# A change to a kernel

A Trainium2 kernel in raw Bass. Each change is traced through the code before it is run; then its result is given, and at the end why.

## The inputs

From the reference program:

~~~python
kernel_name = 'mk_xattn_ffn_d1_seqx_r8_822f3d'
~~~

The reference program's inputs, by name, type and shape:

~~~text
x: float32 [16, 128, 256]
ctx_2048: float32 [16, 128, 256]
L0_xattn_ssm_kernel: float32 [16, 256]
L0_xattn_D: float32 [16]
L0_ffn_w_gate: float32 [256, 8]
L0_ffn_W1: float32 [8, 256, 128]
L0_ffn_b1: float32 [8, 128]
L0_ffn_W2: float32 [8, 128, 256]
L0_ffn_b2: float32 [8, 256]
~~~

## The kernel

This version passes the check below.

~~~python
from contextlib import ExitStack
import concourse.bass as bass
from concourse import mybir
B, HD, L = 16, 128, 256
H, DH = 16, 8
E, I = 8, 128
P = 128
GB = 4
G = B // GB
NC = L // P
CB = NC * GB
TOK = GB * P
ND = DH // 2 + 1
NPAIR = ND * DH
W = DH + ND - 1
HS = 2
STEPS = H // HS
HALF = H // 2
RING = 4
ZW = 72
EPS = 1e-5
EULER = 2.718281828459045
def block_kernel(nc, x, k_src, toep_src, d_src, wgate, w1, b1t, w2, b2, out):
    F32 = mybir.dt.float32
    F32R = mybir.dt.float32r
    ALU = mybir.AluOpType
    ACT = mybir.ActivationFunctionType
    AX = mybir.AxisListType.X
    ctx = ExitStack()
    with ctx:
        def sb(name, shape, dt=F32):
            return ctx.enter_context(nc.sbuf_tensor(name, shape, dt))
        def pb(name):
            return ctx.enter_context(nc.psum_tensor(name, [P, 512], F32))
        def sem(name):
            return ctx.enter_context(nc.semaphore(name))
        toep = sb("toep", [P, H, L])
        w1h = sb("w1h", [P, NC, E, I], F32R)
        w1l = sb("w1l", [P, NC, E, I], F32R)
        w2h = sb("w2h", [P, E, L], F32R)
        w2l = sb("w2l", [P, E, L], F32R)
        wg_sb = sb("wg_sb", [P, NC, E])
        wgh = sb("wgh", [P, NC, E], F32R)
        wgl = sb("wgl", [P, NC, E], F32R)
        b1_sb = sb("b1_sb", [P, E])
        b2_sb = sb("b2_sb", [2 * E, L])
        b2h = sb("b2h", [2 * E, L], F32R)
        b2l = sb("b2l", [2 * E, L], F32R)
        d_sb = sb("d_sb", [P, H])
        ident = sb("ident", [P, P])
        ones = sb("ones", [P, P])
        rank_sb = sb("rank_sb", [P, GB, E])
        half = sb("half", [P, GB])
        euler = sb("euler", [P, GB])
        pick = sb("pick", [2 * E, E, P])
        pickr = sb("pickr", [2 * E, E, P], F32R)
        x_sb = sb("x_sb", [P, B, L])
        xn = sb("xn", [P, GB, L])
        kx = sb("kx", [P, H, NC, GB, W])
        qx = sb("qx", [P, H, NC, GB, W])
        kv = sb("kv", [P, RING, HS, CB * NPAIR])
        z = sb("z", [P, RING, HS, CB, ZW])
        o_sb = sb("o_sb", [P, CB, HD])
        st1 = sb("st1", [P, GB, 6])
        mo1 = sb("mo1", [P, 7, GB])
        rs1 = sb("rs1", [P, GB])
        sh1 = sb("sh1", [P, GB])
        st2 = sb("st2", [P, GB, 6])
        mo2 = sb("mo2", [P, 7, GB])
        rs2 = sb("rs2", [P, GB])
        sh2 = sb("sh2", [P, GB])
        xn2 = sb("xn2", [P, GB, L])
        xh = sb("xh", [P, NC, TOK], F32R)
        xl = sb("xl", [P, NC, TOK], F32R)
        lT = sb("lT", [E, TOK])
        lmax = sb("lmax", [P, GB])
        lsub = sb("lsub", [P, GB, E])
        lexp = sb("lexp", [P, GB, E])
        lsum = sb("lsum", [P, GB])
        lrec = sb("lrec", [P, GB])
        rest = sb("rest", [P, GB, E])
        second = sb("second", [P, GB])
        exp2 = sb("exp2", [P, GB])
        raw2 = sb("raw2", [P, GB])
        eq = sb("eq", [P, GB, E])
        eqr = sb("eqr", [P, GB, E])
        first = sb("first", [P, GB])
        tdif = sb("tdif", [P, GB])
        texp = sb("texp", [P, GB])
        tden = sb("tden", [P, GB])
        tw = sb("tw", [P, GB, 2])
        oh1 = sb("oh1", [P, GB, E])
        oh2 = sb("oh2", [P, GB, E])
        oh1w = sb("oh1w", [P, GB, E])
        oh2w = sb("oh2w", [P, GB, E])
        comb = sb("comb", [P, GB, E])
        combh = sb("combh", [P, GB, E], F32R)
        comb2 = sb("comb2", [P, GB, 2 * E])
        cT = sb("cT", [2 * E, TOK], F32R)
        hg = sb("hg", [P, RING, TOK])
        hw = sb("hw", [P, RING, TOK])
        hh = sb("hh", [P, E, TOK], F32R)
        hl = sb("hl", [P, E, TOK], F32R)
        diag = hg[:].rearrange("p r (q l) -> p (r q) l", l=P)
        w1_raw = hw[:].rearrange("p r (e i) -> p (r e) i", i=I).rearrange("p (c e) i -> p c e i", c=NC)
        w2_raw = hg[:].rearrange("p r (e l) -> p (r e) l", l=L)
        y_ps = [pb(f"y_ps{i}") for i in range(2)]
        m1_ps = [pb(f"m1_ps{i}") for i in range(2)]
        ob_ps = [pb(f"ob_ps{i}") for i in range(2)]
        tr_ps = [pb(f"tr_ps{i}") for i in range(2)]
        down_ps = m1_ps + ob_ps
        last_ps = y_ps + tr_ps
        x0_in = sem("x0_in")
        x_in = sem("x_in")
        kx_in = [sem(f"kx_in{i}") for i in range(2)]
        toep_in = [sem(f"toep_in{i}") for i in range(4)]
        d_in = sem("d_in")
        w_in = sem("w_in")
        stored = sem("stored")
        fill_ok = sem("fill_ok")
        consts = sem("consts")
        diag_ok = sem("diag_ok")
        toep_ok = sem("toep_ok")
        high_ok = sem("high_ok")
        low_ok = sem("low_ok")
        pick_ok = sem("pick_ok")
        moments1 = sem("moments1")
        rstd1 = sem("rstd1")
        shift1 = sem("shift1")
        xn_ok = sem("xn_ok")
        xnT_ps = sem("xnT_ps")
        qx_ok = [sem(f"qx_ok{i}") for i in range(2)]
        kv_ok = sem("kv_ok")
        y_ok = sem("y_ok")
        z_ok = sem("z_ok")
        fold1 = sem("fold1")
        fold2 = sem("fold2")
        fold3 = sem("fold3")
        o_ok = sem("o_ok")
        oT_ps = sem("oT_ps")
        x2_ok = sem("x2_ok")
        moments2 = sem("moments2")
        rstd2 = sem("rstd2")
        shift2 = sem("shift2")
        xn2_ok = sem("xn2_ok")
        x2T_ps = sem("x2T_ps")
        xh_ok = sem("xh_ok")
        xl_ok = sem("xl_ok")
        lT_ps = sem("lT_ps")
        lT_ok = sem("lT_ok")
        logit_ps = sem("logit_ps")
        route = sem("route")
        lexp_ok = sem("lexp_ok")
        exp2_ok = sem("exp2_ok")
        texp_ok = sem("texp_ok")
        cT_ps = sem("cT_ps")
        cT_ok = sem("cT_ok")
        m1_ok = sem("m1_ok")
        gelu_ok = sem("gelu_ok")
        cb_ok = sem("cb_ok")
        hw_ok = sem("hw_ok")
        hh_ok = sem("hh_ok")
        hl_ok = sem("hl_ok")
        hl2_ok = sem("hl2_ok")
        m2_ok = sem("m2_ok")
        out_ok = sem("out_ok")
        MOMENTS = 5
        PARTS = 4
        LOW_POOL = 5
        ROUTE_MAX, ROUTE_SECOND, ROUTE_PAIR = 2, 8, 16
        ROUTE = 25
        def after(eng, s, value):
            if not isinstance(value, int) or value > 0:
                eng.wait_ge(s, value)
        def batches(g, first, n):
            return bass.ds(g * GB + first, n)
        toep_rows = H // len(toep_in)
        block = ctx.enter_context(nc.Block())
        @block.sync
        def _(sp):
            def load_k(g, i):
                hs = slice(i * HALF, (i + 1) * HALF)
                src = k_src[bass.ds(g, 1), :, hs].rearrange("g p h n -> p (g h) n")
                sp.dma_start(kx[:, hs].rearrange("p h c b w -> p h (c b w)"), src).then_inc(kx_in[i], 16)
            def next_k(g):
                for i in range(2):
                    sp.wait_ge(kv_ok, g * STEPS + (i + 1) * (STEPS // 2))
                    load_k(g + 1, i)
            def store(n):
                for t in range(GB):
                    sp.wait_ge(out_ok, n * GB + t + 1)
                    sp.dma_start(out[batches(n, t, 1)].rearrange("b p l -> p b l"),
                                 x_sb[:, batches(n, t, 1), :]).then_inc(stored, 16)
            sp.dma_start(d_sb[:], d_src).then_inc(d_in, 16)
            sp.dma_start(x_sb[:, 0:GB, :], x[0:GB].rearrange("b p l -> p b l")).then_inc(x0_in, 16)
            load_k(0, 0)
            for i, s in enumerate(toep_in):
                h0 = i * toep_rows
                sp.dma_start(toep[:, h0:h0 + toep_rows, :], toep_src[:, h0:h0 + toep_rows, :]).then_inc(s, 16)
                if i == 0:
                    load_k(0, 1)
            sp.dma_start(x_sb[:, GB:B, :], x[GB:B].rearrange("b p l -> p b l")).then_inc(x_in, 16)
            for c in range(NC):
                sp.dma_start(w1_raw[:, c], w1[:, c * P:(c + 1) * P].rearrange("e p i -> p e i")).then_inc(w_in, 16)
            sp.wait_ge(toep_ok, len(toep_in))
            sp.dma_start(w2_raw[:], w2.rearrange("e i l -> i e l")).then_inc(w_in, 16)
            sp.dma_start(wg_sb[:], wgate.rearrange("(c p) e -> p c e", p=P)).then_inc(w_in, 16)
            sp.dma_start(b1_sb[:], b1t).then_inc(w_in, 16)
            sp.dma_start(b2_sb[0:E, :], b2).then_inc(w_in, 16)
            sp.dma_start(b2_sb[E:2 * E, :], b2).then_inc(w_in, 16)
            next_k(0)
            with nc.sync.Fori(1, G - 1) as g:
                next_k(g)
                store(g - 1)
            store(G - 2)
            store(G - 1)
            sp.wait_ge(stored, 16 * B)
        WEIGHTS = 7 * 16
        @block.tensor
        def _(pe):
            def product(o, parts, start, stop):
                (ah, al), (bh, bl) = parts
                nc.tensor.matmul(o, ah, bh, start=start, stop=False)
                nc.tensor.matmul(o, ah, bl, start=False, stop=False)
                return nc.tensor.matmul(o, al, bh, start=False, stop=stop)
            def inputs_T(n):
                after(pe, lT_ok, n - 1)
                after(pe, cT_ok, n - 1)
                pe.wait_ge(xn_ok, (n + 1) * GB)
                for c in range(NC):
                    for b in range(GB):
                        t = nc.tensor.transpose(tr_ps[c][:, b * P:(b + 1) * P],
                                                xn[:, b, c * P:(c + 1) * P], ident[:])
                    t.then_inc(xnT_ps, 1)
            def convolve(g, s, first=False):
                pe.wait_ge(kv_ok, g * STEPS + s + 1)
                for hh in range(HS):
                    h = s * HS + hh
                    if first and h % toep_rows == 0:
                        pe.wait_ge(toep_ok, h // toep_rows + 1)
                    after(pe, z_ok, g * H + h - 1)
                    yp, k = y_ps[h % 2], kv[:, s % RING, hh, :]
                    n = GB * NPAIR
                    nc.tensor.matmul(yp[:, 0:2 * n], toep[:, h, 0:P], k, start=True, stop=False)
                    nc.tensor.matmul(yp[:, n:2 * n], toep[:, h, P:2 * P], k[:, 0:n],
                                     start=False, stop=True).then_inc(y_ok, 1)
            def up(n, e):
                if e >= 2:
                    pe.wait_ge(gelu_ok, n * E + e - 1)
                else:
                    after(pe, out_ok, (n - 1) * GB + e + 1)
                for c in range(NC):
                    t = product(m1_ps[e % 2][:], ((w1h[:, c, e, :], w1l[:, c, e, :]), (xh[:, c, :], xl[:, c, :])),
                                c == 0, c == NC - 1)
                t.then_inc(m1_ok, 1)
            def combine_T(n):
                pe.wait_ge(route, (n + 1) * ROUTE)
                for t in range(GB):
                    last = nc.tensor.transpose(tr_ps[1][0:2 * E, t * P:(t + 1) * P], comb2[:, t, :], ident[:])
                last.then_inc(cT_ps, 1)
            def spread(n, e):
                if e == 0:
                    pe.wait_ge(cT_ok, n + 1)
                if e >= 2:
                    pe.wait_ge(hw_ok, n * E + e - 1)
                else:
                    after(pe, out_ok, n * GB + e - 1)
                nc.tensor.matmul(ob_ps[e % 2][:], pickr[:, e, :], cT[:], start=True, stop=True).then_inc(cb_ok, 1)
            def outputs(n, t, experts, last=False):
                if experts[0] == 0:
                    if last:
                        if t == 0:
                            pe.wait_ge(z_ok, (n + 1) * H)
                    elif t < 2:
                        pe.wait_ge(gelu_ok, n * E + 7 + t)
                    else:
                        pe.wait_ge(hw_ok, n * E + 5 + t)
                o = (last_ps if last else down_ps)[t][:, 0:L]
                tok = slice(t * P, (t + 1) * P)
                for e in experts:
                    if t == 0 and e < LOW_POOL:
                        pe.wait_ge(hl_ok, n * LOW_POOL + e + 1)
                    elif t == 0:
                        pe.wait_ge(hl2_ok, n * (E - LOW_POOL) + e - LOW_POOL + 1)
                    product(o, ((hh[:, e, tok], hl[:, e, tok]), (w2h[:, e, :], w2l[:, e, :])), e == 0, False)
                if experts[-1] == E - 1:
                    nc.tensor.matmul(o, cT[:, tok], b2h[:], start=False, stop=False)
                    nc.tensor.matmul(o, cT[:, tok], b2l[:], start=False, stop=True).then_inc(m2_ok, 1)
            def down(n, experts, last=False):
                for t in range(GB):
                    outputs(n, t, experts, last)
            def attention_T(g, nxt):
                pe.wait_ge(o_ok, (g + 1) * STEPS)
                for p in range(2):
                    if p == 0 and nxt:
                        pe.wait_ge(qx_ok[1], (g + 2) * NC)
                    for bb in range(2):
                        for c in range(NC):
                            t = nc.tensor.transpose(tr_ps[p][:, bb * L + c * P:bb * L + (c + 1) * P],
                                                    o_sb[:, c * GB + 2 * p + bb, :], ident[:])
                    t.then_inc(oT_ps, 1)
            def normed_T(g):
                pe.wait_ge(xn2_ok, (g + 1) * GB)
                for c in range(NC):
                    for b in range(GB):
                        t = nc.tensor.transpose(tr_ps[c][:, b * P:(b + 1) * P],
                                                xn2[:, b, c * P:(c + 1) * P], ident[:])
                    t.then_inc(x2T_ps, 1)
            def logits_T(g):
                pe.wait_ge(xl_ok, (g + 1) * NC)
                for c in range(NC):
                    m = product(tr_ps[0][0:E, :], ((wgh[:, c, :], wgl[:, c, :]), (xh[:, c, :], xl[:, c, :])),
                                c == 0, c == NC - 1)
                m.then_inc(lT_ps, 1)
            def logits(g):
                pe.wait_ge(lT_ok, g + 1)
                for t in range(GB):
                    m = nc.tensor.matmul(tr_ps[1][:, t * E:(t + 1) * E], lT[:, t * P:(t + 1) * P], ident[0:E, 0:E],
                                         start=True, stop=True)
                m.then_inc(logit_ps, 1)
            def iteration(t, prev, tail, nxt):
                n = t - 1
                if prev:
                    up(n, 3)
                    spread(n, 2)
                if tail:
                    convolve(t, 6, not prev)
                if prev:
                    up(n, 4)
                    spread(n, 3)
                    up(n, 5)
                if tail:
                    convolve(t, 7, not prev)
                if prev:
                    spread(n, 4)
                    up(n, 6)
                    spread(n, 5)
                    up(n, 7)
                if tail and nxt:
                    inputs_T(t + 1)
                if nxt:
                    convolve(t + 1, 0, not tail)
                    if not tail:
                        inputs_T(t + 1)
                if tail:
                    attention_T(t, nxt)
                if prev:
                    spread(n, 6)
                    spread(n, 7)
                if nxt:
                    convolve(t + 1, 1, not tail)
                if prev:
                    down(n, range(LOW_POOL))
                if tail:
                    normed_T(t)
                if prev:
                    outputs(n, 0, range(LOW_POOL, E))
                    outputs(n, 1, range(LOW_POOL, E))
                if tail:
                    if not prev:
                        pe.wait_ge(high_ok, PARTS)
                        pe.wait_ge(low_ok, 1)
                    logits_T(t)
                if nxt:
                    convolve(t + 1, 2, not tail)
                if prev:
                    outputs(n, 2, range(LOW_POOL, E))
                if tail:
                    logits(t)
                if prev:
                    outputs(n, 3, range(LOW_POOL, E))
                if nxt:
                    convolve(t + 1, 3, not tail)
                if tail:
                    if not prev:
                        pe.wait_ge(low_ok, PARTS)
                        pe.wait_ge(pick_ok, 1)
                    up(t, 0)
                    up(t, 1)
                    combine_T(t)
                    up(t, 2)
                    spread(t, 0)
                if nxt:
                    convolve(t + 1, 4, not tail)
                if tail:
                    spread(t, 1)
                if nxt:
                    convolve(t + 1, 5, not tail)
            def last_group(n):
                up(n, 3)
                spread(n, 2)
                for e in range(4, E):
                    up(n, e)
                    spread(n, e - 1)
                    down(n, range(e - 4, e - 3), True)
                spread(n, E - 1)
                down(n, range(E - 4, E), True)
            pe.wait_ge(consts, 1)
            iteration(-1, False, False, True)
            iteration(0, False, True, True)
            with nc.tensor.Fori(1, G - 1) as t:
                iteration(t, True, True, True)
            iteration(G - 1, True, True, False)
            last_group(G - 1)
        @block.scalar
        def _(act):
            def inputs(n, i):
                after(act, z_ok, (n - 1) * H + (i + 1) * HALF)
                hs = slice(i * HALF, (i + 1) * HALF)
                for c in range(NC):
                    act.wait_ge(xnT_ps, n * NC + c + 1)
                    src = tr_ps[c][:].rearrange("p (b h i) -> p b h i", b=GB, h=H)[:, :, hs, :]
                    d = qx[:, hs, c, :, :].rearrange("p h b w -> p b h w")
                    nc.scalar.copy(d[:, :, :, 0:DH], src)
                    nc.scalar.copy(d[:, :, :, DH:W], src[:, :, :, 0:W - DH]).then_inc(qx_ok[i], 1)
            def norm(g, dst, rs, sh, shift, done):
                act.wait_ge(shift, g + 1)
                for b in range(GB):
                    nc.scalar.activation(dst[:, b, :], x_sb[:, batches(g, b, 1), :].rearrange("p b l -> p (b l)"),
                                         ACT.Identity, bias=sh[:, b:b + 1], scale=rs[:, b:b + 1]).then_inc(done, 1)
            def norm1(n):
                after(act, xnT_ps, n * NC)
                norm(n, xn, rs1, sh1, shift1, xn_ok)
            def normed(g):
                after(act, x2T_ps, g * NC)
                norm(g, xn2, rs2, sh2, shift2, xn2_ok)
                after(act, m1_ok, g * E)
                for c in range(NC):
                    act.wait_ge(x2T_ps, g * NC + c + 1)
                    nc.scalar.copy(xh[:, c, :], tr_ps[c][:]).then_inc(xh_ok, 1)
                act.wait_ge(lT_ps, g + 1)
                nc.scalar.copy(lT[:], tr_ps[0][0:E, :]).then_inc(lT_ok, 1)
            def gelu(n, e):
                act.wait_ge(m1_ok, n * E + e + 1)
                if e >= RING:
                    act.wait_ge(hw_ok, n * E + e - RING + 1)
                nc.scalar.activation(hg[:, e % RING, :], m1_ps[e % 2][:], ACT.Gelu,
                                     bias=b1_sb[:, e:e + 1], scale=1.0).then_inc(gelu_ok, 1)
            def high(n, e):
                act.wait_ge(hw_ok, n * E + e + 1)
                nc.scalar.copy(hh[:, e, :], hw[:, e % RING, :]).then_inc(hh_ok, 1)
            def combine(n):
                act.wait_ge(cT_ps, n + 1)
                nc.scalar.copy(cT[:], tr_ps[1][0:2 * E, :]).then_inc(cT_ok, 1)
            def router(n):
                act.wait_ge(route, n * ROUTE + 2)
                nc.scalar.activation(lexp[:], lsub[:], ACT.Exp).then_inc(lexp_ok, 1)
            def iteration(t, prev, tail, nxt):
                n = t - 1
                if prev:
                    gelu(n, 4)
                    gelu(n, 5)
                    high(n, 2)
                if nxt:
                    norm1(t + 1)
                if prev:
                    high(n, 3)
                if nxt:
                    inputs(t + 1, 0)
                if prev:
                    gelu(n, 6)
                    gelu(n, 7)
                if nxt:
                    inputs(t + 1, 1)
                if prev:
                    for e in range(4, E):
                        high(n, e)
                if tail:
                    normed(t)
                    router(t)
                    if not prev:
                        act.wait_ge(low_ok, PARTS)
                    gelu(t, 0)
                    gelu(t, 1)
                    combine(t)
                    gelu(t, 2)
                    high(t, 0)
                    gelu(t, 3)
                    high(t, 1)
            norm1(0)
            inputs(0, 0)
            inputs(0, 1)
            act.wait_ge(w_in, WEIGHTS)
            for dst, src in ((wgh, wg_sb[:]), (w1h, w1_raw), (w2h, w2_raw), (b2h, b2_sb[:])):
                nc.scalar.copy(dst[:], src).then_inc(high_ok, 1)
            iteration(0, False, True, True)
            with nc.scalar.Fori(1, G - 1) as t:
                iteration(t, True, True, True)
            iteration(G - 1, True, True, False)
            for e in range(4, E):
                gelu(G - 1, e)
                high(G - 1, e - 2)
            high(G - 1, E - 2)
            high(G - 1, E - 1)
        @block.vector
        def _(dve):
            def norm(g, st, mo, moments):
                k = [0]
                def step(ins):
                    k[0] += 1
                    ins.then_inc(moments, 1)
                    if k[0] < MOMENTS:
                        dve.wait_ge(moments, g * MOMENTS + k[0])
                for b in range(GB):
                    last = nc.vector.bn_stats(st[:, b, :], x_sb[:, batches(g, b, 1), :].rearrange("p b l -> p (b l)"))
                step(last)
                nc.vector.tensor_tensor(mo[:, 0], st[:, :, 1], st[:, :, 4], ALU.add)
                nc.vector.tensor_tensor(mo[:, 1], st[:, :, 1], st[:, :, 4], ALU.subtract)
                step(nc.vector.tensor_tensor(mo[:, 2], st[:, :, 2], st[:, :, 5], ALU.add))
                nc.vector.tensor_scalar(mo[:, 3], mo[:, 0], -0.5, None, ALU.mult)
                step(nc.vector.scalar_tensor_tensor(mo[:, 4], mo[:, 1], L / 4, mo[:, 1], ALU.mult, ALU.mult))
                step(nc.vector.tensor_tensor(mo[:, 5], mo[:, 4], mo[:, 2], ALU.add))
                step(nc.vector.tensor_scalar(mo[:, 6], mo[:, 5], 1 / L, EPS, ALU.mult, ALU.add))
                assert k[0] == MOMENTS
            def norm1(n):
                norm(n, st1, mo1, moments1)
            def norm2(g):
                norm(g, st2, mo2, moments2)
            def times_q(g, h):
                s, hh_ = h // HS, h % HS
                if h % HALF == 0:
                    dve.wait_ge(qx_ok[h // HALF], (g + 1) * NC)
                if hh_ == 0:
                    after(dve, o_ok, g * STEPS + s - RING + 1)
                dve.wait_ge(y_ok, g * H + h + 1)
                yv = y_ps[h % 2][:, 0:CB * NPAIR].rearrange("p (c d i) -> p c d i", c=CB, d=ND)
                q = qx[:, h, :, :, :].rearrange("p c b w -> p (c b) w")
                q_far = bass.AP(tensor=q.tensor, offset=q.offset, ap=[*q.ap[:2], [1, ND], [1, DH]])
                rows = z[:, s % RING, hh_, :, :]
                nc.vector.tensor_tensor(rows[:, :, 0:NPAIR].rearrange("p c (d i) -> p c d i", d=ND),
                                        yv, q_far, ALU.mult)
                q_near = bass.AP(tensor=q.tensor, offset=q.offset, ap=[*q.ap[:2], [0, ND - 2], [1, DH]])
                lo = NPAIR + 1
                mirror = rows[:, :, lo:lo + (ND - 2) * (DH + 1)].rearrange(
                    "p c (d i) -> p c d i", d=ND - 2)[:, :, :, 0:DH]
                nc.vector.tensor_tensor(mirror, yv[:, :, 1:ND - 1, :], q_near, ALU.mult).then_inc(z_ok, 1)
            def fold(g, s, k):
                if k == 0:
                    dve.wait_ge(z_ok, g * H + (s + 1) * HS)
                else:
                    dve.wait_ge(fold1, g * STEPS + s + 1)
                n = 32 >> k
                zz = z[:, s % RING].rearrange("p h c w -> p (h c) w")
                nc.vector.tensor_tensor(zz[:, :, 0:n], zz[:, :, 0:n], zz[:, :, n:2 * n],
                                        ALU.add).then_inc((fold1, fold2)[k], 1)
            def attend(g, s):
                for k in range(HS):
                    times_q(g, s * HS + k)
                    if s:
                        fold(g, s - 1, k)
            def attend_rest(g):
                for k in range(2):
                    fold(g, STEPS - 1, k)
            def residual(g):
                for p in range(2):
                    dve.wait_ge(oT_ps, g * 2 + p + 1)
                    xs = x_sb[:, batches(g, 2 * p, 2), :]
                    nc.vector.tensor_tensor(xs, xs, tr_ps[p][:].rearrange("p (b l) -> p b l", b=2),
                                            ALU.add).then_inc(x2_ok, 1)
            def stepper(n, done):
                k = [done]
                def step(ins, wait=True):
                    k[0] += 1
                    ins.then_inc(route, 1)
                    if wait:
                        dve.wait_ge(route, n * ROUTE + k[0])
                    return k[0]
                return step
            def wide(ap):
                return bass.AP(tensor=ap.tensor, offset=ap.offset, ap=[*ap.ap[:2], [0, E]])
            def router_max(n):
                step = stepper(n, 0)
                lg = tr_ps[1][:, 0:GB * E].rearrange("p (t e) -> p t e", t=GB)
                dve.wait_ge(logit_ps, n + 1)
                step(nc.vector.reduce_max(lmax[:], lg, AX))
                done = step(nc.vector.tensor_tensor(lsub[:], lg, wide(lmax[:]), ALU.subtract), wait=False)
                assert done == ROUTE_MAX
            def router_top(n):
                step = stepper(n, ROUTE_MAX)
                def first_of(found, oh):
                    step(nc.vector.tensor_tensor(eqr[:], found, rank_sb[:], ALU.mult))
                    step(nc.vector.reduce_max(first[:], eqr[:], AX))
                    step(nc.vector.tensor_tensor(oh, rank_sb[:], wide(first[:]), ALU.is_equal))
                dve.wait_ge(route, n * ROUTE + ROUTE_MAX)
                step(nc.vector.tensor_scalar(eq[:], lsub[:], 0.0, None, ALU.is_equal))
                first_of(eq[:], oh1[:])
                step(nc.vector.scalar_tensor_tensor(rest[:], oh1[:], -3e38, lsub[:], ALU.mult, ALU.add))
                done = step(nc.vector.reduce_max(second[:], rest[:], AX))
                assert done == ROUTE_SECOND
                step(nc.vector.tensor_tensor(eq[:], rest[:], wide(second[:]), ALU.is_equal))
                first_of(eq[:], oh2[:])
                dve.wait_ge(lexp_ok, n + 1)
                step(nc.vector.reduce_sum(lsum[:], lexp[:], AX))
                step(nc.vector.reciprocal(lrec[:], lsum[:]))
                dve.wait_ge(exp2_ok, n + 1)
                step(nc.vector.tensor_tensor(raw2[:], exp2[:], lrec[:], ALU.mult))
                done = step(nc.vector.tensor_tensor(tdif[:], raw2[:], lrec[:], ALU.subtract), wait=False)
                assert done == ROUTE_PAIR
            def router_combine(n):
                step = stepper(n, ROUTE_PAIR)
                dve.wait_ge(texp_ok, n + 1)
                step(nc.vector.tensor_scalar(tden[:], texp[:], 1.0, None, ALU.add))
                step(nc.vector.reciprocal(tw[:, :, 0], tden[:]))
                step(nc.vector.tensor_tensor(tw[:, :, 1], texp[:], tw[:, :, 0], ALU.mult))
                step(nc.vector.tensor_tensor(oh1w[:], oh1[:], wide(tw[:, :, 0]), ALU.mult), wait=False)
                step(nc.vector.tensor_tensor(oh2w[:], oh2[:], wide(tw[:, :, 1]), ALU.mult))
                step(nc.vector.tensor_tensor(comb[:], oh1w[:], oh2w[:], ALU.add))
                step(nc.vector.tensor_copy(combh[:], comb[:]))
                step(nc.vector.tensor_copy(comb2[:, :, 0:E], combh[:].bitcast(F32)), wait=False)
                done = step(nc.vector.tensor_tensor(comb2[:, :, E:2 * E], comb[:], combh[:].bitcast(F32),
                                                    ALU.subtract), wait=False)
                assert done == ROUTE
            def weigh(n, e):
                dve.wait_ge(gelu_ok, n * E + e + 1)
                dve.wait_ge(cb_ok, n * E + e + 1)
                if e >= RING:
                    dve.wait_ge(hh_ok, n * E + e - RING + 1)
                    dve.wait_ge(hl_ok, n * LOW_POOL + e - RING + 1)
                nc.vector.tensor_tensor(hw[:, e % RING, :], hg[:, e % RING, :], ob_ps[e % 2][:],
                                        ALU.mult).then_inc(hw_ok, 1)
            def low(n, e):
                dve.wait_ge(hh_ok, n * E + e + 1)
                nc.vector.tensor_tensor(hl[:, e, :], hw[:, e % RING, :], hh[:, e, :].bitcast(F32),
                                        ALU.subtract).then_inc(hl2_ok, 1)
            def weight_low(i):
                part, full, high = ((wgl, wg_sb[:], wgh), (w1l, w1_raw, w1h), (w2l, w2_raw, w2h),
                                    (b2l, b2_sb[:], b2h))[i]
                dve.wait_ge(high_ok, i + 1)
                nc.vector.tensor_tensor(part[:], full, high[:].bitcast(F32), ALU.subtract).then_inc(low_ok, 1)
            def lows(g):
                for c in range(NC):
                    dve.wait_ge(xh_ok, g * NC + c + 1)
                    nc.vector.tensor_tensor(xl[:, c, :], tr_ps[c][:], xh[:, c, :].bitcast(F32),
                                            ALU.subtract).then_inc(xl_ok, 1)
            def finish(n, t, last=False):
                dve.wait_ge(m2_ok, n * GB + t + 1)
                xs = x_sb[:, batches(n, t, 1), :].rearrange("p b l -> p (b l)")
                nc.vector.tensor_tensor(xs, xs, (last_ps if last else down_ps)[t][:, 0:L], ALU.add).then_inc(out_ok, 1)
            def iteration(t, prev, tail, nxt):
                n = t - 1
                if tail:
                    if nxt:
                        norm1(t + 1)
                    attend(t, 6)
                if prev:
                    weigh(n, 2)
                    weigh(n, 3)
                if tail:
                    attend(t, 7)
                    attend_rest(t)
                if prev:
                    weigh(n, 4)
                    weigh(n, 5)
                if nxt:
                    attend(t + 1, 0)
                if tail:
                    residual(t)
                    dve.wait_ge(x2_ok, (t + 1) * 2)
                if prev:
                    weigh(n, 6)
                if tail:
                    norm2(t)
                if prev:
                    weigh(n, 7)
                if nxt:
                    attend(t + 1, 1)
                if prev:
                    for e in range(LOW_POOL, E):
                        low(n, e)
                elif tail:
                    weight_low(0)
                    weight_low(1)
                if tail:
                    lows(t)
                    if not prev:
                        weight_low(2)
                        weight_low(3)
                if nxt:
                    attend(t + 1, 2)
                if prev:
                    finish(n, 0)
                if tail:
                    router_max(t)
                    router_top(t)
                if prev:
                    finish(n, 1)
                    finish(n, 2)
                if tail:
                    router_combine(t)
                if prev:
                    finish(n, 3)
                if nxt:
                    attend(t + 1, 3)
                if tail:
                    weigh(t, 0)
                if nxt:
                    attend(t + 1, 4)
                if tail:
                    weigh(t, 1)
                if nxt:
                    attend(t + 1, 5)
            nc.vector.memset(z[:, :, :, :, NPAIR:ZW], 0.0)
            dve.wait_ge(x0_in, 16)
            norm1(0)
            for i, s in enumerate(toep_in):
                dve.wait_ge(diag_ok, i + 1)
                dve.wait_ge(s, 16)
                hs = slice(i * toep_rows, (i + 1) * toep_rows)
                nc.vector.tensor_tensor(toep[:, hs, 0:P], toep[:, hs, 0:P], diag[:, hs], ALU.add).then_inc(toep_ok, 1)
            iteration(-1, False, False, True)
            dve.wait_ge(consts, 2)
            nc.vector.tensor_copy(pickr[:], pick[:]).then_inc(pick_ok, 1)
            dve.wait_ge(x_in, 16)
            iteration(0, False, True, True)
            with nc.vector.Fori(1, G - 1) as t:
                iteration(t, True, True, True)
            iteration(G - 1, True, True, False)
            for e in range(2, E):
                weigh(G - 1, e)
            for e in range(LOW_POOL, E):
                low(G - 1, e)
            for t in range(GB):
                finish(G - 1, t, True)
        @block.gpsimd
        def _(pool):
            def rstd(g, mo, rs, sh, moments, rstd_, shift):
                pool.wait_ge(moments, (g + 1) * MOMENTS)
                nc.gpsimd.tensor_tensor(rs[:], mo[:, 6], half[:], ALU.pow).then_inc(rstd_, 1)
                pool.wait_ge(rstd_, g + 1)
                nc.gpsimd.tensor_tensor(sh[:], mo[:, 3], rs[:], ALU.mult).then_inc(shift, 1)
            def rstd_1(n):
                rstd(n, mo1, rs1, sh1, moments1, rstd1, shift1)
            def rstd_2(g):
                rstd(g, mo2, rs2, sh2, moments2, rstd2, shift2)
            def pairs(g, s):
                if s % (STEPS // 2) == 0:
                    pool.wait_ge(kx_in[s * HS // HALF], (g + 1) * 16)
                after(pool, y_ok, g * H + (s - RING + 1) * HS)
                k = kx[:, s * HS:(s + 1) * HS].rearrange("p h c b w -> p (h c b) w")
                near = bass.AP(tensor=k.tensor, offset=k.offset, ap=[*k.ap[:2], [0, ND], [1, DH]])
                far = bass.AP(tensor=k.tensor, offset=k.offset, ap=[*k.ap[:2], [1, ND], [1, DH]])
                dst = kv[:, s % RING].rearrange("p h (c d i) -> p (h c) d i", d=ND, i=DH)
                nc.gpsimd.tensor_tensor(dst, near, far, ALU.mult).then_inc(kv_ok, 1)
            def folds(g, s):
                zz = z[:, s % RING].rearrange("p h c w -> p (h c) w")
                n = g * STEPS + s + 1
                pool.wait_ge(fold2, n)
                nc.gpsimd.tensor_tensor(zz[:, :, 0:8], zz[:, :, 0:8], zz[:, :, 8:16], ALU.add).then_inc(fold3, 1)
                pool.wait_ge(fold3, n)
                if s == 0:
                    after(pool, oT_ps, g * 2)
                dst = o_sb[:, :, s * HS * DH:(s + 1) * HS * DH].rearrange("p c (h j) -> p h c j", h=HS)
                zh = z[:, s % RING]
                nc.gpsimd.tensor_tensor(dst, zh[:, :, :, 0:8], zh[:, :, :, 64:72], ALU.add).then_inc(o_ok, 1)
            def low(n, e):
                pool.wait_ge(hh_ok, n * E + e + 1)
                nc.gpsimd.tensor_tensor(hl[:, e, :], hw[:, e % RING, :], hh[:, e, :].bitcast(F32),
                                        ALU.subtract).then_inc(hl_ok, 1)
            def second_exp(n):
                pool.wait_ge(route, n * ROUTE + ROUTE_SECOND)
                nc.gpsimd.tensor_tensor(exp2[:], euler[:], second[:], ALU.pow).then_inc(exp2_ok, 1)
            def pair_exp(n):
                pool.wait_ge(route, n * ROUTE + ROUTE_PAIR)
                nc.gpsimd.tensor_tensor(texp[:], euler[:], tdif[:], ALU.pow).then_inc(texp_ok, 1)
            def iteration(t, prev, tail, nxt):
                n = t - 1
                if tail and nxt:
                    rstd_1(t + 1)
                    pairs(t + 1, 0)
                if prev:
                    low(n, 0)
                    low(n, 1)
                if tail:
                    folds(t, 5)
                if prev:
                    low(n, 2)
                if tail:
                    folds(t, 6)
                    folds(t, 7)
                    if nxt:
                        pairs(t + 1, 1)
                if prev:
                    low(n, 3)
                    low(n, 4)
                if nxt:
                    pairs(t + 1, 2)
                if tail:
                    rstd_2(t)
                if nxt:
                    pairs(t + 1, 3)
                    folds(t + 1, 0)
                    pairs(t + 1, 4)
                    folds(t + 1, 1)
                if tail:
                    second_exp(t)
                    pair_exp(t)
                if nxt:
                    pairs(t + 1, 5)
                    folds(t + 1, 2)
                    pairs(t + 1, 6)
                    folds(t + 1, 3)
                    pairs(t + 1, 7)
                    folds(t + 1, 4)
            nc.gpsimd.memset(half[:], -0.5)
            nc.gpsimd.memset(euler[:], EULER)
            nc.gpsimd.memset(ones[:], 1.0).then_inc(fill_ok, 1)
            pool.wait_ge(fill_ok, 1)
            nc.gpsimd.affine_select(ident[:], ones[:], [[-1, P]], compare_op=ALU.is_equal, fill=0.0,
                                    base=0, channel_multiplier=1).then_inc(consts, 1)
            pool.wait_ge(d_in, 16)
            for i in range(len(toep_in)):
                d_wide = bass.AP(tensor=d_sb, offset=i * toep_rows, ap=[[H, P], [1, toep_rows], [0, P]])
                nc.gpsimd.affine_select(diag[:, i * toep_rows:(i + 1) * toep_rows], d_wide, [[0, toep_rows], [-1, P]],
                                        compare_op=ALU.is_equal, fill=0.0, base=0,
                                        channel_multiplier=1).then_inc(diag_ok, 1)
            pairs(0, 0)
            rstd_1(0)
            pairs(0, 1)
            nc.gpsimd.iota(rank_sb[:], [[0, GB], [-1, E]], base=E, channel_multiplier=0,
                           allow_small_or_imprecise_dtypes=True)
            nc.gpsimd.memset(pick[:], 0.0).then_inc(fill_ok, 1)
            for r in range(2):
                pool.wait_ge(fill_ok, 2 + r)
                nc.gpsimd.affine_select(pick[:], pick[:], [[-1, E], [0, P]], compare_op=ALU.not_equal, fill=1.0,
                                        base=-r * E, channel_multiplier=1).then_inc((fill_ok, consts)[r], 1)
            iteration(-1, False, False, True)
            iteration(0, False, True, True)
            with nc.gpsimd.Fori(1, G - 1) as t:
                iteration(t, True, True, True)
            iteration(G - 1, True, True, False)
            iteration(G, True, False, False)
def kernel(x, ctx_2048, L0_xattn_ssm_kernel, L0_xattn_D, L0_ffn_w_gate, L0_ffn_W1, L0_ffn_b1, L0_ffn_W2, L0_ffn_b2):
    import numpy as np
    import concourse.bacc as bacc
    from concourse.bass_utils import run_bass_kernel_spmd as run
    nc = bacc.Bacc("TRN2", target_bir_lowering=False, num_devices=1)
    ssm = np.asarray(L0_xattn_ssm_kernel)
    k = np.asarray(ctx_2048).reshape(G, GB, H, DH, NC, P).transpose(0, 5, 2, 4, 1, 3)
    ahead = np.concatenate([np.zeros((H, P), ssm.dtype), ssm], axis=1)
    arrays = {
        "x": np.asarray(x),
        "k": np.concatenate([k, k[..., :W - DH]], axis=-1).reshape(G, P, H, CB * W),
        "ssm": np.stack([ahead[:, P - m:P - m + L] for m in range(P)]),
        "d": np.broadcast_to(np.asarray(L0_xattn_D)[None, :], (P, H)),
        "w_gate": np.asarray(L0_ffn_w_gate),
        "w1": np.asarray(L0_ffn_W1),
        "b1t": np.asarray(L0_ffn_b1).T,
        "w2": np.asarray(L0_ffn_W2),
        "b2": np.asarray(L0_ffn_b2),
    }
    arrays = {name: np.ascontiguousarray(a) for name, a in arrays.items()}
    args = [nc.dram_tensor(name, a.shape, mybir.dt.from_np(a.dtype), kind="ExternalInput").ap()
            for name, a in arrays.items()]
    out = nc.dram_tensor("out", (B, HD, L), mybir.dt.float32, kind="ExternalOutput").ap()
    block_kernel(nc, *args, out)
    r = run(nc, [arrays], core_ids=[0])
    return r.results[0]["out"]
~~~

## The check

Each version is built for the chip and then run in the instruction-level simulator with its race detector on. The run must end, and the outputs must be finite and agree with the reference within bounds. A version can fail by a data race, a semaphore race, a deadlock, NaN or inf, wrong values, a read of memory that it has not written, or a refusal by the build. The simulator fills memory that was never written with NaN and refuses most reads of bytes that still belong to an earlier tile.

## Change 1, to the kernel above

~~~diff
--- before.py
+++ after.py
@@ -111,6 +111,7 @@
         down_ps = m1_ps + ob_ps
         last_ps = y_ps + tr_ps
         x0_in = sem("x0_in")
+        x1_in = sem("x1_in")
         x_in = sem("x_in")
         kx_in = [sem(f"kx_in{i}") for i in range(2)]
         toep_in = [sem(f"toep_in{i}") for i in range(4)]
@@ -123,6 +124,7 @@
         toep_ok = sem("toep_ok")
         high_ok = sem("high_ok")
         low_ok = sem("low_ok")
+        w1l_ok = sem("w1l_ok")
         pick_ok = sem("pick_ok")
         moments1 = sem("moments1")
         rstd1 = sem("rstd1")
@@ -191,15 +193,17 @@
                     sp.wait_ge(out_ok, n * GB + t + 1)
                     sp.dma_start(out[batches(n, t, 1)].rearrange("b p l -> p b l"),
                                  x_sb[:, batches(n, t, 1), :]).then_inc(stored, 16)
+            sp.dma_start(x_sb[:, 0:GB, :], x[0:GB].rearrange("b p l -> p b l")).then_inc(x0_in, 16)
             sp.dma_start(d_sb[:], d_src).then_inc(d_in, 16)
-            sp.dma_start(x_sb[:, 0:GB, :], x[0:GB].rearrange("b p l -> p b l")).then_inc(x0_in, 16)
             load_k(0, 0)
             for i, s in enumerate(toep_in):
                 h0 = i * toep_rows
                 sp.dma_start(toep[:, h0:h0 + toep_rows, :], toep_src[:, h0:h0 + toep_rows, :]).then_inc(s, 16)
                 if i == 0:
                     load_k(0, 1)
-            sp.dma_start(x_sb[:, GB:B, :], x[GB:B].rearrange("b p l -> p b l")).then_inc(x_in, 16)
+                if i == 1:
+                    sp.dma_start(x_sb[:, GB:2 * GB, :], x[GB:2 * GB].rearrange("b p l -> p b l")).then_inc(x1_in, 16)
+            sp.dma_start(x_sb[:, 2 * GB:B, :], x[2 * GB:B].rearrange("b p l -> p b l")).then_inc(x_in, 16)
             for c in range(NC):
                 sp.dma_start(w1_raw[:, c], w1[:, c * P:(c + 1) * P].rearrange("e p i -> p e i")).then_inc(w_in, 16)
             sp.wait_ge(toep_ok, len(toep_in))
@@ -226,12 +230,13 @@
             def inputs_T(n):
                 after(pe, lT_ok, n - 1)
                 after(pe, cT_ok, n - 1)
-                pe.wait_ge(xn_ok, (n + 1) * GB)
-                for c in range(NC):
-                    for b in range(GB):
+                for b in range(GB):
+                    pe.wait_ge(xn_ok, n * GB + b + 1)
+                    for c in range(NC):
                         t = nc.tensor.transpose(tr_ps[c][:, b * P:(b + 1) * P],
                                                 xn[:, b, c * P:(c + 1) * P], ident[:])
-                    t.then_inc(xnT_ps, 1)
+                        if b == GB - 1:
+                            t.then_inc(xnT_ps, 1)
             def convolve(g, s, first=False):
                 pe.wait_ge(kv_ok, g * STEPS + s + 1)
                 for hh in range(HS):
@@ -300,12 +305,13 @@
                                                     o_sb[:, c * GB + 2 * p + bb, :], ident[:])
                     t.then_inc(oT_ps, 1)
             def normed_T(g):
-                pe.wait_ge(xn2_ok, (g + 1) * GB)
-                for c in range(NC):
-                    for b in range(GB):
+                for b in range(GB):
+                    pe.wait_ge(xn2_ok, g * GB + b + 1)
+                    for c in range(NC):
                         t = nc.tensor.transpose(tr_ps[c][:, b * P:(b + 1) * P],
                                                 xn2[:, b, c * P:(c + 1) * P], ident[:])
-                    t.then_inc(x2T_ps, 1)
+                        if b == GB - 1:
+                            t.then_inc(x2T_ps, 1)
             def logits_T(g):
                 pe.wait_ge(xl_ok, (g + 1) * NC)
                 for c in range(NC):
@@ -361,11 +367,13 @@
                         pe.wait_ge(high_ok, PARTS)
                         pe.wait_ge(low_ok, 1)
                     logits_T(t)
+                    if not prev:
+                        logits(t)
                 if nxt:
                     convolve(t + 1, 2, not tail)
                 if prev:
                     outputs(n, 2, range(LOW_POOL, E))
-                if tail:
+                if tail and prev:
                     logits(t)
                 if prev:
                     outputs(n, 3, range(LOW_POOL, E))
@@ -373,7 +381,8 @@
                     convolve(t + 1, 3, not tail)
                 if tail:
                     if not prev:
-                        pe.wait_ge(low_ok, PARTS)
+                        pe.wait_ge(low_ok, PARTS - 1)
+                        pe.wait_ge(w1l_ok, 1)
                         pe.wait_ge(pick_ok, 1)
                     up(t, 0)
                     up(t, 1)
@@ -451,9 +460,8 @@
                     gelu(n, 4)
                     gelu(n, 5)
                     high(n, 2)
-                if nxt:
-                    norm1(t + 1)
-                if prev:
+                    if nxt:
+                        norm1(t + 1)
                     high(n, 3)
                 if nxt:
                     inputs(t + 1, 0)
@@ -469,7 +477,7 @@
                     normed(t)
                     router(t)
                     if not prev:
-                        act.wait_ge(low_ok, PARTS)
+                        act.wait_ge(low_ok, PARTS - 1)
                     gelu(t, 0)
                     gelu(t, 1)
                     combine(t)
@@ -480,6 +488,7 @@
             norm1(0)
             inputs(0, 0)
             inputs(0, 1)
+            norm1(1)
             act.wait_ge(w_in, WEIGHTS)
             for dst, src in ((wgh, wg_sb[:]), (w1h, w1_raw), (w2h, w2_raw), (b2h, b2_sb[:])):
                 nc.scalar.copy(dst[:], src).then_inc(high_ok, 1)
@@ -613,6 +622,8 @@
             def weigh(n, e):
                 dve.wait_ge(gelu_ok, n * E + e + 1)
                 dve.wait_ge(cb_ok, n * E + e + 1)
+                if e == 0 and isinstance(n, int) and n == 0:
+                    dve.wait_ge(w1l_ok, 1)
                 if e >= RING:
                     dve.wait_ge(hh_ok, n * E + e - RING + 1)
                     dve.wait_ge(hl_ok, n * LOW_POOL + e - RING + 1)
@@ -622,11 +633,9 @@
                 dve.wait_ge(hh_ok, n * E + e + 1)
                 nc.vector.tensor_tensor(hl[:, e, :], hw[:, e % RING, :], hh[:, e, :].bitcast(F32),
                                         ALU.subtract).then_inc(hl2_ok, 1)
-            def weight_low(i):
-                part, full, high = ((wgl, wg_sb[:], wgh), (w1l, w1_raw, w1h), (w2l, w2_raw, w2h),
-                                    (b2l, b2_sb[:], b2h))[i]
-                dve.wait_ge(high_ok, i + 1)
-                nc.vector.tensor_tensor(part[:], full, high[:].bitcast(F32), ALU.subtract).then_inc(low_ok, 1)
+            def weight_low(part, full, high, highs):
+                dve.wait_ge(high_ok, highs)
+                nc.vector.tensor_tensor(part, full, high[:].bitcast(F32), ALU.subtract).then_inc(low_ok, 1)
             def lows(g):
                 for c in range(NC):
                     dve.wait_ge(xh_ok, g * NC + c + 1)
@@ -639,7 +648,7 @@
             def iteration(t, prev, tail, nxt):
                 n = t - 1
                 if tail:
-                    if nxt:
+                    if prev and nxt:
                         norm1(t + 1)
                     attend(t, 6)
                 if prev:
@@ -668,18 +677,21 @@
                     for e in range(LOW_POOL, E):
                         low(n, e)
                 elif tail:
-                    weight_low(0)
-                    weight_low(1)
+                    weight_low(wgl[:], wg_sb[:], wgh, 1)
                 if tail:
                     lows(t)
                     if not prev:
-                        weight_low(2)
-                        weight_low(3)
+                        weight_low(w2l[:], w2_raw, w2h, 3)
+                        weight_low(b2l[:], b2_sb[:], b2h, 4)
+                        dve.wait_ge(consts, 2)
+                        nc.vector.tensor_copy(pickr[:], pick[:]).then_inc(pick_ok, 1)
+                        router_max(t)
+                        router_top(t)
                 if nxt:
                     attend(t + 1, 2)
                 if prev:
                     finish(n, 0)
-                if tail:
+                if tail and prev:
                     router_max(t)
                     router_top(t)
                 if prev:
@@ -707,11 +719,12 @@
                 dve.wait_ge(s, 16)
                 hs = slice(i * toep_rows, (i + 1) * toep_rows)
                 nc.vector.tensor_tensor(toep[:, hs, 0:P], toep[:, hs, 0:P], diag[:, hs], ALU.add).then_inc(toep_ok, 1)
+            dve.wait_ge(x1_in, 16)
+            dve.wait_ge(shift1, 1)
+            norm1(1)
             iteration(-1, False, False, True)
-            dve.wait_ge(consts, 2)
-            nc.vector.tensor_copy(pickr[:], pick[:]).then_inc(pick_ok, 1)
+            iteration(0, False, True, True)
             dve.wait_ge(x_in, 16)
-            iteration(0, False, True, True)
             with nc.vector.Fori(1, G - 1) as t:
                 iteration(t, True, True, True)
             iteration(G - 1, True, True, False)
@@ -765,7 +778,8 @@
             def iteration(t, prev, tail, nxt):
                 n = t - 1
                 if tail and nxt:
-                    rstd_1(t + 1)
+                    if prev:
+                        rstd_1(t + 1)
                     pairs(t + 1, 0)
                 if prev:
                     low(n, 0)
@@ -792,6 +806,9 @@
                     pairs(t + 1, 4)
                     folds(t + 1, 1)
                 if tail:
+                    if not prev:
+                        pool.wait_ge(high_ok, 2)
+                        nc.gpsimd.tensor_tensor(w1l[:], w1_raw, w1h[:].bitcast(F32), ALU.subtract).then_inc(w1l_ok, 1)
                     second_exp(t)
                     pair_exp(t)
                 if nxt:
@@ -816,6 +833,8 @@
             pairs(0, 0)
             rstd_1(0)
             pairs(0, 1)
+            pool.wait_ge(xn_ok, GB)
+            rstd_1(1)
             nc.gpsimd.iota(rank_sb[:], [[0, GB], [-1, E]], base=E, channel_multiplier=0,
                            allow_small_or_imprecise_dtypes=True)
             nc.gpsimd.memset(pick[:], 0.0).then_inc(fill_ok, 1)
~~~

### Trace

1. The hunks, in order.
- New semaphores `x1_in` and `w1l_ok`.
- SP: `x0_in` load issued before `d_in`. Group 1 of `x_sb` gets its own DMA on `x1_in`. `x_in` now covers `x_sb[:, 8:16]`.
- PE `inputs_T` and `normed_T`: loops swapped (b outer), waits per batch on `xn_ok`/`xn2_ok`; `tr_ps[0..1]`, `xnT_ps`, `x2T_ps`.
- PE `iteration`: `logits(0)` moves ahead of `convolve(1, 2)`. `low_ok` wait is 3, plus `w1l_ok` 1.
- ACT: `norm1(1)` moves into the prologue; in `iteration`, `norm1` runs only with `prev`. `low_ok` wait is 3.
- DVE: `weigh(0, 0)` waits for `w1l_ok`; `weight_low` takes arguments and no longer makes `w1l`.
- DVE: `norm1(1)` in the prologue. The `pickr` copy, `router_max(0)` and `router_top(0)` move ahead of `attend(1, 2)`. The `x_in` wait follows `iteration(0)`.
- Pool: `rstd_1(1)` in the prologue after `xn_ok` 4. `w1l` subtraction sits before `second_exp(0)`.

2. Does the split of x leave a read unordered? DVE waits `x1_in` 16 before `norm1(1)`, which reads `x_sb[:, 4:8]`. ACT reads those bytes only after `shift1` 2, which follows `moments1` 10. Groups 2 and 3 are first read by `norm1(2)` in `iteration(1)` and `norm1(3)` in `iteration(2)`, after `dve.wait_ge(x_in, 16)`. During `iteration(0)` the residual writes group 0 only, disjoint from the pending DMA. Closed.

3. Can early `norm1(1)` overwrite `mo1` while Pool reads it? `dve.wait_ge(shift1, 1)` requires `sh` of group 0 to be complete, and that instruction is the last reader of `mo1[:, 3]`. For `rs1` and `sh1`, Pool waits `xn_ok` 4, so the four ACT reads are over. Counts: `norm1(1)` raises `moments1` from 5 to 10, and `rstd_1(1)` waits for 10. Groups 2 and 3 come from `iteration(1)` and `iteration(2)`, so each group is computed once on all three engines.

4. Does that prologue lock? Pool delivers `shift1` 1 after `pairs(0, 0)`, with no wait on `norm1(1)`. ACT `norm1(0)` then gives `xn_ok` 4. DVE passes the toep loop on `diag_ok`, already issued by Pool, then `x1_in`. Pool passes `moments1` 10 and gives `shift1` 2. PE `inputs_T(0)` needs only `xn_ok` 1 to 4. It terminates.

5. Do the swapped transposes reuse `tr_ps` too soon? For n=1, `xn_ok` must reach 5. The increment to 5 is on ACT's `norm1(1)`, issued behind `inputs(0, 0)` and `inputs(0, 1)`; the Trainium skill's PSUM page describes the ScalarE queue as strict FIFO, and `norm1(1)` also waits for `xnT_ps` 2. So the copies out of `tr_ps` come earlier. `normed_T(0)` at `xn2_ok` 1 follows `shift2` 1, and thus `norm2(0)`, which DVE starts after `x2_ok` 2. The increments at b=3 go c=0 then c=1, matching ACT's `c + 1` waits. No suspicion remains.

6. Weight parts. `low_ok` now counts `wgl`, `w2l`, `b2l`: 3 = `PARTS - 1`. ACT's `gelu(0, 0)` overwrites `hg` (`w2_raw`) after `low_ok` 3. `weigh(0, 0)` overwrites `hw` (`w1_raw`) after `w1l_ok` 1, and t is the int 0 there. PE's `up(0, 0)` waits `w1l_ok` 1. Pool writes an F32R SBUF tile from SBUF sources, no PSUM, as its `low` does. Data order is sound.

7. Is every wait in the moved router reachable? DVE's `iteration(0)` order is now: `attend(0, 6)`, `attend(0, 7)`, `attend_rest(0)`, `attend(1, 0)`, `residual(0)`, `norm2(0)`, `attend(1, 1)`, `weight_low` of `wgl`, `lows(0)`, two more `weight_low`, `pickr`, `router_max(0)`, `router_top(0)`, and only then `attend(1, 2)`. Inside `router_top(0)` stand `dve.wait_ge(lexp_ok, n + 1)` and `dve.wait_ge(exp2_ok, n + 1)`. `lexp_ok` comes from ACT `router(0)` after `route` 2 and is met. `logit_ps` 1 is met as well, since PE now issues `logits(0)` before `convolve(1, 2)`.

8. Who raises `exp2_ok`? Only Pool's `second_exp(0)`. Pool's `iteration(0)` order: `pairs(1, 0)`, `folds(0, 5)`, `folds(0, 6)`, `folds(0, 7)`, `pairs(1, 1)`, `pairs(1, 2)`, `rstd_2(0)`, `pairs(1, 3)`, `folds(1, 0)`, `pairs(1, 4)`, `folds(1, 1)`, then the new `w1l` block, then `second_exp(0)`. `folds(1, 1)` executes `pool.wait_ge(fold2, n)` with n = 1*8 + 1 + 1 = 10.

9. What is `fold2` when DVE reaches `exp2_ok`? Group 0 gives 8, the last in `attend_rest(0)`. `attend(1, 0)` has s=0 and folds nothing. `attend(1, 1)` folds s=0, giving 9. The tenth increment is `fold(1, 1, 1)`, inside `attend(1, 2)`, behind `router_top(0)` on DVE. So Pool waits for `fold2` 10 from DVE, while DVE waits for `exp2_ok` 1 from Pool. No other engine increments either semaphore.

10. Could the old order have had the same cycle? There `attend(1, 2)` preceded `router_top(0)`, so `fold2` reached 10 first. The loop iterations with `prev` keep that order. The cycle exists only in `iteration(0)`, on every schedule.

11. The rest of the machine stalls with it. PE passes `convolve(1, 2)` h=4, which needs `z_ok` 19, and stops at h=5, which needs `z_ok` 20: `attend(1, 0)` and `attend(1, 1)` give exactly 16+4 = 20, so h=5 passes, and `convolve(1, 3)` at h=6 needs 21 and stops. ACT waits in `gelu(0, 0)` for `m1_ok` 1, as `up(0, 0)` sits behind that convolution.

12. Ranking: no race or illegal operand was found ahead of this point. The cycle between `exp2_ok` and `fold2` is certain, in group 0's router. The forecast is a hang.

Verdict before the run: it deadlocks (chance of passing: 2 in 100).

### Result

The version deadlocked.

~~~text
DeadlockException: Deadlock detected!
simulate(): machine quiescent with 42 timeline(s) still parked — deadlock:
  core 0 I-1270: parked on SemWait { wait: SyncWait { sync_type: semaphore, id: 152, ant_name: Some("m1_ok"), wait_mode: sem_ge_imm, wait_value: Some(1), wait_reg: None }, receive_overhead_ns: 8 }
  core 0 I-1776: parked on SemWait { wait: SyncWait { sync_type: semaphore, id: 148, ant_name: Some("exp2_ok"), wait_mode: sem_ge_imm, wait_value: Some(1), wait_reg: None }, receive_overhead_ns: 7 }
  core 0 I-2643: parked on SemWait { wait: SyncWait { sync_type: semaphore, id: 131, ant_name: Some("fold2"), wait_mode: sem_ge_imm, wait_value: Some(10), wait_reg: None }, receive_overhead_ns: 35 }
[cut]
~~~

## Trying a fix

Steps 8 and 9 found it: I-1776 is the `exp2_ok` 1 wait, I-2643 `fold2` 10, and step 11 has the `m1_ok` 1 wait, I-1270. Pool must issue `second_exp(0)` before `folds(1, 1)`; this keeps the early router. The listing is cut.

~~~diff
--- before.py
+++ after.py
@@ -805,4 +805,6 @@
                     folds(t + 1, 0)
                     pairs(t + 1, 4)
+                    if tail and not prev:
+                        second_exp(t)
                     folds(t + 1, 1)
                 if tail:
@@ -810,5 +812,6 @@
                         pool.wait_ge(high_ok, 2)
                         nc.gpsimd.tensor_tensor(w1l[:], w1_raw, w1h[:].bitcast(F32), ALU.subtract).then_inc(w1l_ok, 1)
-                    second_exp(t)
+                    else:
+                        second_exp(t)
                     pair_exp(t)
                 if nxt:
~~~

`second_exp(0)` needs only `route` 8, which DVE raises after `attend(1, 1)` and before its `exp2_ok` wait. DVE then reaches `attend(1, 2)` and raises `fold2` to 10, so `folds(1, 1)`, the `w1l` subtraction and `pair_exp(0)` follow. Later groups keep their order, and each group still raises `exp2_ok` once. The remaining risk is a race in the moved prologue that the deadlock hid; the printed waits appear to cover it. Chance of passing: 90 in 100.

The patched version passed the check.

The run confirms that issuing `second_exp(0)` before `folds(1, 1)` removes the deadlock, and it shows no fault hidden behind it; the patched version was not run on a chip. The patch cures the fault and keeps the early router. On the Pool queue `second_exp(0)` now stands ahead of both `folds(1, 1)` and the `w1l` subtraction. Placing `router_top(0)` after `attend(1, 2)` on DVE would also break the cycle, but takes back part of the change.

## Why change 1 failed

Each queue runs in program order and stops at an unmet wait. That comes from the code and the message. Before the change, `attend(1, 2)` stood ahead of `router_top(0)` on the vector queue, so DVE raised `fold2` to 10 before it waited for `exp2_ok`. The Trainium skill's page on debugging hangs lists unsatisfiable semaphore waits as a cause of kernel hangs, so a chip would hang too (not run).

The trace in hindsight. The forecast was right, and steps 7 to 9 decided it. Step 11 contains a false phrase: "stops at h=5, which needs `z_ok` 20". The value needed is 16 + 5 - 1 = 20, and 20 had been reached, so h=5 passes and h=6, needing 21, stops; the same step corrects itself. Step 1 is wrong that the `pickr` copy moves ahead of `attend(1, 2)`: it already stood ahead of it, before `iteration(0)`, and the change moves it later, into that iteration; the forecast does not rest on this. Step 5 worked only n=1 and group 0 for the swapped transposes. The pass of the patched version, which keeps those loops, the split load of x and the early `norm1(1)`, settles those doubts for the simulator.

To carry over. When a block with cross-engine waits is moved earlier on one queue, find the producer of each wait on its own queue and check that nothing ahead of that producer waits, directly or through another queue, for work now placed behind the moved block.
